# A change to a kernel

A Trainium2 kernel in raw Bass. Each change is traced through the code before it is run; then its result is given, and at the end why.

## The inputs

The reference program's inputs, by name, type and shape:

~~~text
L0_attn_x: float32 [4, 1024, 128]
L0_attn_log_A_real: float32 [128, 64]
L0_attn_A_imag: float32 [128, 64]
L0_attn_C_re: float32 [128, 64]
L0_attn_C_im: float32 [128, 64]
L0_attn_log_dt: float32 [128]
L0_attn_D: float32 [128]
L0_attn_ln_w: float32 [128]
L0_attn_ln_b: float32 [128]
L0_ffn_Wg: float32 [8, 128]
L0_ffn_W1: float32 [8, 341, 128]
L0_ffn_W2: float32 [8, 341, 128]
L0_ffn_W3: float32 [8, 128, 341]
L1_attn_W_query: float32 [128, 128]
L1_attn_W_key: float32 [128, 128]
L1_attn_W_value: float32 [128, 128]
L1_ffn_Wg: float32 [128, 8]
L1_ffn_bg: float32 [8]
L1_ffn_Wt: float32 [128, 1]
L1_ffn_bt: float32 [1]
L1_ffn_W1: float32 [8, 128, 512]
L1_ffn_b1: float32 [8, 512]
L1_ffn_W2: float32 [8, 512, 128]
L1_ffn_b2: float32 [8, 128]
~~~

## The kernel

This version passes the check below. Parts that the changes do not touch are left out, as marked.

~~~python
import math
from contextlib import ExitStack
import numpy as np
import concourse.bass as bass
from concourse import mybir
F32 = mybir.dt.float32
F32R = mybir.dt.float32r
ALU = mybir.AluOpType
ACT = mybir.ActivationFunctionType
AX = mybir.AxisListType
B, L, H = 4, 1024, 128
N = 64
P = 128
G = L // P
W = B * P
E = 8
# ... lines 17 to 22 left out
T = G * B
NC = (2 * B * L - E) // W + E
WA, WC = 2 * HID0, 2 * HID0 + J0 * P
assert NC % 2 == 1
GW = 10
# ... lines 28 to 30 left out
LO = 32
LAGS = 2 * LO
# ... lines 33 to 35 left out
C = 512
CT = C // P
M = C // P
# ... lines 39 to 48 left out
        self.sem, self.n = sem, 0
    def mark(self, instruction):
        instruction.then_inc(self.sem, 1)
        self.n += 1
        return self.n
def program(nc, x, state_params, log_dt, skip, ln_w, ln_b, wg0, w0, lag_row,
            dft_fwd, dft_inv, wqkv, wg1, gate_bias, w1_1, b1, w2_1, b2, out):
    ctx = ExitStack()
    with ctx:
        def sb(name, shape, dt=F32):
            return ctx.enter_context(nc.sbuf_tensor(name, shape, dt))
        def sem(name):
            return ctx.enter_context(nc.semaphore(name))
        kernel_dram = nc.dram_tensor("kernel_dram", (H, LO, LO), F32).ap()
        gates_dram = nc.dram_tensor("gates_dram", (T, E, P), F32).ap()
        x_slots = nc.dram_tensor("x_slots", (NC * W, H), F32).ap()
        y_slots = nc.dram_tensor("y_slots", (NC * W, H), F32).ap()
        WCOLS = 2 * E * HID1 + 3 * P + GW + 6
        w_hi = sb("w_hi", [P, WCOLS], F32R)
        w_lo = sb("w_lo", [P, WCOLS], F32R)
        xn = sb("xn", [P, G, W])
        acc = sb("acc", [P, G, W])
        gate2 = sb("gate2", [P, 2, T])
        slot = sb("slot", [P, 2, T], mybir.dt.int32)
# ... lines 73 to 88 stand in the diff
        b1_sb = sb("b1_sb", [P, E * J1])
        b2_sb = sb("b2_sb", [P, E])
        mid = sb("mid", [P, 6, 2 * B])
        mid_mv = sb("mid_mv", [P, 2, B, 2])
# ... lines 93 to 98 stand in the diff
        zeros = tmp("zeros", [P, W])
        before = tmp("before", [P, P])
# ... lines 101 to 108 left out
        kc = tmp("kc", [P, 2, 7, CH, LAGS])
# ... lines 110 to 122 left out
        hid_lo = tmp("hid_lo", [P, J0, W], F32R)
        yo = tmp("yo", [P, 2, 4, P])
# ... lines 125 to 130 stand in the diff
        khat = tmp("khat", [P, M, 4, P])
        xs = tmp("xs", [P, 2, W])
        xn1 = tmp("xn1", [P, 2, W])
        k_nat = z[:, 3, 0].rearrange("p a b -> p (a b)")
        k_t = z[:, 2, 0].rearrange("p a b -> p (a b)").rearrange("p (t h) -> p t h", h=P)
        phase.close()
        phase = ExitStack()
        xt1_hi = tmp("xt1_hi", [P, G, W], F32R)
# ... lines 139 to 151 stand in the diff
        hid1 = tmp("hid1", [P, 4, W])
        hid1_hi = tmp("hid1_hi", [P, 4, W], F32R)
# ... lines 154 to 162 left out
        ps = ctx.enter_context(nc.psum_tensor("ps", [P, 8, W], F32))
# ... lines 164 to 210 left out
        second_in = [sem(f"second_in{g}") for g in range(G)]
        kernel_in = sem("kernel_in")
# ... lines 213 to 218 stand in the diff
        k_t_copied = sem("k_t_copied")
        khat_mm = sem("khat_mm")
# ... lines 221 to 229 left out
        skip_done = sem("skip_done")
# ... lines 231 to 242 left out
        xt1_hi_done = sem("xt1_hi_done")
        xt1_lo_done = sem("xt1_lo_done")
        logits1_done = sem("logits1_done")
        logits1_read = sem("logits1_read")
        gates_out = sem("gates_out")
        gate_exp_done = sem("gate_exp_done")
        gate_soft = sem("gate_soft")
        gates1_done = sem("gates1_done")
        gates1_turned = sem("gates1_turned")
        gates1_copied = sem("gates1_copied")
        qkv_mm = sem("qkv_mm")
        qkv_hi_done = sem("qkv_hi_done")
        qkv_lo_done = sem("qkv_lo_done")
        s_done = sem("s_done")
# ... lines 257 to 262 stand in the diff
        pv_done = sem("pv_done")
        pv_copied = sem("pv_copied")
# ... lines 265 to 277 left out
        row_step = sem("row_step")
# ... lines 279 to 293 left out
        pieces1 = [(wqkv, lambda a: a.rearrange("p (k e) -> p k e", k=3), QKV, 3 * P), (wg1, lambda a: a, GATE1, GW)]
        for e in range(E):
# ... lines 296 to 310 stand in the diff
                sp.dma_start(xn[:, g, :].rearrange("p (b h) -> p b h", b=B),
                             x[:, g * P:(g + 1) * P, :].rearrange("b p h -> p b h")).then_inc(x_in[g], 16)
            sp.dma_start(small[:], state_params).then_inc(small_in, 16)
            for half in range(2):
                sp.dma_start(ks[half * N:(half + 1) * N, 0, :],
                             log_dt[half * HH:(half + 1) * HH].partition_broadcast(N)).then_inc(small_in, 16)
            sp.dma_start(consts[:], lag_row.partition_broadcast(P)).then_inc(small_in, 16)
# ... lines 318 to 320 left out
                         zeros[:].unsqueeze(1).broadcast_to((P, NC, W))).then_inc(zeros_out, 16)
            for n, (src, view, col, cols) in enumerate(pieces1):
# ... lines 323 to 334 stand in the diff
                    heads = half * HH + c * CH
                    sp.dma_start(kernel_dram[heads:heads + CH].rearrange("j m n -> m j n"),
                                 k_out[:, c % 2, half]).then_inc(k_stored[c % 2], 16)
# ... lines 338 to 366 left out
            all_chunks(sp, chunk_loads)
            y_store(NC - 1, 0)
# ... lines 369 to 374 stand in the diff
                    sp.wait_ge(x1_done, g - 1)
# ... lines 376 to 385 stand in the diff
            for e in range(4):
                gate1_load(0, e)
# ... lines 388 to 407 left out
        def _(pool):
            nc.gpsimd.memset(zeros[:], 0.0).then_inc(zeros_done, 1)
            nc.gpsimd.memset(ident[:], 0.0).then_inc(pool_step, 1)
# ... lines 411 to 413 left out
            nc.gpsimd.affine_select(out=ident[:], in_=ident[:], compare_op=ALU.not_equal, fill=1.0, base=0,
                                    pattern=[[-1, P]], channel_multiplier=1).then_inc(ident_done, 1)
            nc.gpsimd.affine_select(out=before[:], in_=before[:], compare_op=ALU.is_gt, fill=0.0, base=0,
                                    pattern=[[1, P]], channel_multiplier=-1).then_inc(ident_done, 1)
            for n, (_, _, col, cols) in enumerate(pieces1):
# ... lines 419 to 426 stand in the diff
            pool.wait_ge(slots_done, 3)
            for t in range(T):
# ... lines 429 to 449 left out
            for t in range(T):
                nc.gpsimd.indirect_dma_start(rows(acc, t), None, y_slots, of_slots(0, t)).then_inc(first_in, 16)
            pool.wait_ge(z_ready, M)
            def second_outputs(g):
# ... lines 454 to 459 stand in the diff
            for_batch = lambda a: a.rearrange("p (b h) -> p b h", b=B)
            def skip_term(g):
                nc.gpsimd.tensor_tensor(for_batch(xn[:, g]), for_batch(xn[:, g]), row(0), ALU.mult).then_inc(skip_done, 1)
            skip_term(0)
            for g in range(G):
# ... lines 465 to 467 left out
                nc.gpsimd.tensor_tensor(for_batch(xs[:, g % 2]), for_batch(xs[:, g % 2]), row(2), ALU.add).then_inc(xb_done, 1)
                if g + 1 < G:
# ... lines 470 to 475 stand in the diff
            w_next = [0]
            def weights(count):
                for n in range(w_next[0], min(w_next[0] + count, len(pieces1))):
                    _, _, col, cols = pieces1[n]
                    act_e.wait_ge(wst1_in[n % 2], 16 * (n // 2 + 1))
                    copy(w_hi[:, col:col + cols], wst1[:, n % 2, 0:cols]).then_inc(w1_hi_done, 1)
                    w_next[0] = n + 1
            act_e.wait_ge(stats_done, 1)
            nc.scalar.activation(rstd[:], mv[:, :, 1], ACT.Sqrt, bias=eps[:]).then_inc(root_done, 1)
            for g in range(G):
                act_e.wait_ge(xt_done, g + 1)
                copy(xt[:, g % 2], ps[:, g % 2]).then_inc(xt_copied, 1)
                weights(1)
            act_e.wait_ge(decay_done, 1)
            nc.scalar.activation(ks[:, 5], ks[:, 4], ACT.Tanh, scale=0.5).then_inc(trig_done, 1)
            nc.scalar.activation(ks[:, 6], ks[:, 4], ACT.Exp).then_inc(trig_done, 1)
            act_e.wait_ge(top2_done, 1)
            nc.scalar.activation(p2, m2, ACT.Exp).then_inc(top2_exp_done, 1)
            act_e.wait_ge(phase_done, 1)
# ... lines 495 to 497 left out
            def k_copy(c):
                for half in range(2):
                    act_e.wait_ge(k_mm_done, 2 * c + half + 1)
                    if c >= 2 and half == 0:
                        act_e.wait_ge(k_stored[c % 2], 32 * (c // 2))
                    copy(k_out[:, c % 2, half], ps[0:LO, 4 + 2 * (c % 2) + half].rearrange("p (a b) -> p a b", a=CH)).then_inc(k_copied, 1)
            for c in range(KC):
                s = c % 2
                act_e.wait_ge(decay_done, c + 2)
                nc.scalar.activation(kc[:, s, 3], kc[:, s, 3], ACT.Exp).then_inc(exp_done, 1)
                act_e.wait_ge(phase_done, c + 2)
                nc.scalar.activation(kc[:, s, 4], kc[:, s, 0], ACT.Sin, scale=TWO_PI).then_inc(sin_done, 1)
                nc.scalar.activation(kc[:, s, 5], kc[:, s, 0], ACT.Sin, scale=TWO_PI / 2).then_inc(sin_done, 1)
                act_e.wait_ge(sin_done, 3 * c + 2)
# ... lines 512 to 515 left out
            def up_high(q, k, s):
                act_e.wait_ge(wraw_in[s], (k + 1) * 16)
                copy(wc[:, s, 0, 0:WA], wraw[:, s, 0:WA]).then_inc(up_hi_done, 1)
            def down_high(q, s):
                if not (isinstance(q, int) and q < 2):
                    act_e.wait_ge(chunk_done, q - 1)
                copy(wc[:, s, 0, WA:WC], wraw[:, s, WA:WC]).then_inc(down_hi_done, 1)
            def input_high(q, s):
                act_e.wait_ge(xct_done, q + 1)
                copy(xct_hi[:, s], ps[:, 6]).then_inc(xct_hi_done, 1)
            def output_half(q, k, s):
                act_e.wait_ge(chunk_done, q + 1)
                act_e.wait_ge(y_stored[s], (k + 1) * 16)
                copy(yo[:, s], y_parts[:, :, 1]).then_inc(y_half_copied, 1)
            def chunk_act(q, k, s):
                for j in range(J0):
                    f, r = width0(j), (s + j) % 2
                    act_e.wait_ge(up_done, q * J0 + j + 1)
# ... lines 534 to 544 left out
            act_e.wait_ge(tables_done, 2 * KC)
            act_e.wait_ge(w1_lo_done, len(pieces1))
# ... lines 547 to 549 left out
            all_chunks(act_e, chunk_act)
            output_half(NC - 1, (NC - 1) // 2, 0)
            act_e.wait_ge(k_t_done, 1)
            for a in range(2):
                copy(k_t[:, 4 * a:4 * a + 4], ps[:, a].rearrange("p (t h) -> p t h", t=4)).then_inc(k_t_copied, 1)
            for m in range(M):
                act_e.wait_ge(khat_mm, m + 1)
                copy(khat[:, m].rearrange("p (c r) h -> p r c h", c=2),
                     ps[:, 4 + m].rearrange("p (r c h) -> p r c h", r=2, c=2)).then_inc(khat_copied, 1)
            def root(i, signal, wait):
                act_e.wait_ge(*wait)
                nc.scalar.activation(mid[:, 2 * i, 0:B], mid_mv[:, i, :, 1], ACT.Sqrt, bias=eps[:]).then_inc(signal, 1)
            def high_part(g):
                act_e.wait_ge(xt1_done, g + 1)
                copy(xt1_hi[:, g], ps[:, 4 + g % 2]).then_inc(xt1_hi_done, 1)
            for g in range(G):
                root(0, root1_done, (mid_stats, g + 1))
                if g >= 1:
# ... lines 568 to 577 stand in the diff
                    copy(turned_dst(pt_hi, n, a), turned_src(a)).then_inc(pt_hi_done, 1)
            def softmax_exp(n):
# ... lines 580 to 611 stand in the diff
                    nc.scalar.activation(hid1[:, u % 4], ps[:, u % 4], ACT.Gelu_apprx_tanh, bias=b1_sb[:, u:u + 1])
                    nc.scalar.activation(hid1_hi[:, u % 4], ps[:, u % 4], ACT.Gelu_apprx_tanh,
                                         bias=b1_sb[:, u:u + 1]).then_inc(hid1_done, 1)
            with act_e.Fori(0, G) as g:
                hidden1(g)
        @block.vector
        def _(dve):
            step = Tally(dve_step)
            need = lambda v: dve.wait_ge(dve_step, v)
            tt, ts, stt = nc.vector.tensor_tensor, nc.vector.tensor_scalar, nc.vector.scalar_tensor_tensor
            mul, add, sub = ALU.mult, ALU.add, ALU.subtract
# ... lines 623 to 625 left out
            def inverse_root(r, var, t):
                v = step.mark(nc.vector.reciprocal(r, r))
# ... lines 628 to 632 left out
                v = step.mark(ts(t, t, -0.5, 1.5, mul, add))
# ... lines 634 to 636 left out
            for g in range(G):
# ... lines 638 to 642 left out
                for b in range(B):
                    last = nc.vector.bn_aggr(mv[:, g * B + b], stats[:, (g % 2) * B + b])
            last.then_inc(stats_done, 1)
            dve.wait_ge(root_done, 1)
            inverse_root(rstd[:], mv[:, :, 1], newton[:])
            for g in range(G):
                for b in range(B):
                    t = g * B + b
                    v = nc.vector.tensor_scalar(xn[:, g, b * P:(b + 1) * P], xn[:, g, b * P:(b + 1) * P],
                                                mv[:, t, 0:1], rstd[:, t:t + 1], sub, mul)
# ... lines 653 to 659 left out
            v = step.mark(ts(X, X, 88.0, -87.0, ALU.min, ALU.max))
            need(v)
            v = step.mark(ts(NN, X, 1.0 / math.log(2.0), None, mul))
            need(v)
            v = step.mark(ts(NN, NN, MAGIC, MAGIC, add, sub))
# ... lines 665 to 669 left out
            v = step.mark(ts(PP, R, 1.0 / math.factorial(7), None, mul))
# ... lines 671 to 674 left out
            v = step.mark(ts(power, NN, 127.0, 2.0 ** 23, add, mul))
# ... lines 676 to 679 left out
            step.mark(ts(K(3), K(2), -1.0, None, mul))
# ... lines 681 to 684 left out
            step.mark(tt(K(10), K(9), th_hi[:].bitcast(F32), sub))
            v = step.mark(ts(K(11), th_hi[:].bitcast(F32), INV_2PI_HI, None, mul))
            need(v)
            v = step.mark(ts(K(12), K(11), MAGIC, MAGIC, add, sub))
            need(v)
            step.mark(tt(K(11), K(11), K(12), sub))
            v = step.mark(ts(K(13), K(10), INV_2PI_HI, None, mul))
# ... lines 692 to 696 left out
            v = step.mark(ts(K(15), K(14), MAGIC_13, MAGIC_13, add, sub))
            need(v)
            v = step.mark(tt(K(11), K(11), K(15), sub))
            need(v)
            v = step.mark(tt(K(16), K(11), K(13), add))
            step.mark(ts(K(12), K(14), MAGIC, MAGIC, add, sub))
            need(step.n)
            nc.vector.tensor_tensor(K(12), K(14), K(12), sub).then_inc(phase_done, 1)
            wide = lambda a: a.unsqueeze(2).broadcast_to((P, T, E))
            revb = rev.unsqueeze(1).broadcast_to((P, T, E))
# ... lines 707 to 723 left out
            tt(m2, m2, m1, sub).then_inc(top2_done, 1)
            tt(member, oh1, oh2, add).then_inc(member_done, 1)
            dve.wait_ge(top2_exp_done, 1)
            v = step.mark(ts(p1, p2, 1.0, None, add))
            need(v)
            v = step.mark(nc.vector.reciprocal(p1, p1))
# ... lines 730 to 739 left out
            src, dst, d = count_a, count_b, 1
            while d < T:
                need(step.n)
                step.mark(nc.vector.tensor_copy(dst[:, 0:d], src[:, 0:d]))
                step.mark(tt(dst[:, d:], src[:, d:], src[:, :T - d], add))
                src, dst, d = dst, src, 2 * d
            need(step.n)
            v = step.mark(tt(dst, src, in_tile, sub))
            R_ = lambda i: route[:, i]
            step.mark(ts(R_(0), src[:, T - 1], 1.0 / W, (W - 1) / 2.0 / W, mul, add))
# ... lines 750 to 779 left out
            ts(expert_of[:], expert_f[:], float(E - 1), None, ALU.min).then_inc(slots_done, 1)
# ... lines 781 to 820 left out
            def angles(c):
# ... lines 822 to 831 left out
                v1 = step.mark(tt(k(0), k(0), k(1), sub))
# ... lines 833 to 835 left out
                v1 = step.mark(ts(k(1), k(0), MAGIC, MAGIC, add, sub))
                need(v1)
                tt(k(0), k(0), k(1), sub).then_inc(phase_done, 1)
            def powers(c):
# ... lines 840 to 843 left out
                v1 = step.mark(ts(k(1), k(5), -2.0, 1.0, mul, add))
# ... lines 845 to 854 left out
                tt(g_(0), g_(0), g_(2), sub).then_inc(tables_done, 1)
                tt(g_(1), g_(1), g_(3), sub).then_inc(tables_done, 1)
# ... lines 857 to 861 left out
            def input_low(q, s):
                dve.wait_ge(xct_hi_done, q + 1)
                tt(xct_lo[:, s], ps[:, 6], xct_hi[:, s].bitcast(F32), sub).then_inc(xct_lo_done, 1)
            def down_low(q, s):
                dve.wait_ge(down_hi_done, q + 1)
                tt(wc[:, s, 1, WA:WC], wraw[:, s, WA:WC], wc[:, s, 0, WA:WC].bitcast(F32), sub).then_inc(down_lo_done, 1)
# ... lines 868 to 890 left out
            for half, (o_re, o_im) in enumerate(((sub, add), (add, sub))):
                m = slice(2 * half, 2 * half + 2)
# ... lines 893 to 895 left out
            for m in range(M):
# ... lines 897 to 910 left out
                tt(Z(0, 0), Z(0, 0), T_(0), sub)
                tt(Z(0, 1), Z(0, 1), T_(1), add)
                step.mark(tt(Z(1, 0), Z(1, 0), T_(2), sub))
                step.mark(tt(Z(1, 1), Z(1, 1), T_(3), add))
                step.mark(tt(T_(4), T_(4), T_(5), sub))
# ... lines 916 to 919 left out
            def moments(src, i, signal):
                for b in range(B):
                    v = step.mark(nc.vector.bn_stats(stats[:, b], src[:, b * P:(b + 1) * P]))
# ... lines 923 to 926 left out
            def normalise(dst, src, i, signal):
                inverse_root(mid[:, 2 * i, 0:B], mid_mv[:, i, :, 1], mid[:, 2 * i + 1, 0:B])
                for b in range(B):
                    c = slice(b * P, (b + 1) * P)
                    last = ts(dst[:, c], src[:, c], mid_mv[:, i, b, 0:1], mid[:, 2 * i, b:b + 1], sub, mul)
# ... lines 932 to 941 left out
            def layer0_sum(g):
# ... lines 943 to 946 left out
                for k, y in enumerate((acc, prod)):
                    if k:
                        need(v)
                    for b in range(B):
                        c = slice(b * P, (b + 1) * P)
# ... lines 952 to 960 left out
            def low1(g):
                dve.wait_ge(xt1_hi_done, g + 1)
                tt(xt1_lo[:, g], ps[:, 4 + g % 2], xt1_hi[:, g].bitcast(F32), sub).then_inc(xt1_lo_done, 1)
            for g in range(G):
# ... lines 965 to 968 left out
                if g >= 1:
                    low1(g - 1)
# ... lines 971 to 992 stand in the diff
                    tt(turned_dst(pt_lo, n, a), turned_src(a), turned_dst(pt_hi, n, a).bitcast(F32), sub).then_inc(pt_lo_done, 1)
# ... lines 994 to 999 stand in the diff
                need(v)
                v = step.mark(nc.vector.reduce_max(gs[:, 0], gw, AX.X))
                need(v)
                tt(gw, gw, per_token(0), sub).then_inc(gate_soft, 1)
            def gate_weights():
                dve.wait_ge(gate_exp_done, 2)
                step.mark(nc.vector.reduce_sum(gs[:, 0], gw, AX.X))
                v = step.mark(ts(thr, thr, THRESHOLD / 2, THRESHOLD / 2, mul, add))
                need(v)
                v = step.mark(nc.vector.reciprocal(gs[:, 0], gs[:, 0]))
# ... lines 1010 to 1012 left out
                v = step.mark(tt(gw, gw, thr.broadcast_to((P, T, E)), sub))
                need(v)
                v = step.mark(ts(gw, gw, 0.0, None, ALU.max))
# ... lines 1016 to 1018 left out
                v = step.mark(ts(gs[:, 1], gs[:, 0], 0.0, None, ALU.is_equal))
# ... lines 1020 to 1022 left out
                v = step.mark(nc.vector.reciprocal(gs[:, 0], gs[:, 0]))
# ... lines 1024 to 1046 stand in the diff
                stt(part1[:, e % 2], ps[:, 4 + e % 2], b2_sb[:, e:e + 1], gate_row1[:, e % 4], add, mul).then_inc(part1_done, 1)
            def join1(g, e):
                a = acc[:, bass.ds(g, 1), :].rearrange("p a w -> p (a w)")
# ... lines 1050 to 1058 left out
            def hidden1(g, first=False, last=False):
                for u in range(UN1):
                    e, j = divmod(u, J1)
                    dve.wait_ge(hid1_done, g * UN1 + u + 1)
                    tt(hid1_lo[:, u % 4], hid1[:, u % 4], hid1_hi[:, u % 4].bitcast(F32), sub).then_inc(hid1_lo_done, 1)
                    if not (first and e == 0):
                        to, ex = (g, e - 1) if e else (g - 1, E - 1)
                        if j == 2:
                            weigh1(to, ex)
                        if j == 3:
# ... lines 1069 to 1075 stand in the diff
            hidden1(G - 1, last=True)
            weigh1(G - 1, E - 1)
# ... lines 1078 to 1080 left out
        def _(pe):
            mm = nc.tensor.matmul
            def three(dst, a_hi, a_lo, b_hi, b_lo, first=True, last=True):
                mm(dst, a_lo, b_hi, start=first, stop=False)
                mm(dst, a_hi, b_lo, start=False, stop=False)
                return mm(dst, a_hi, b_hi, start=False, stop=last)
# ... lines 1087 to 1094 left out
            for g in range(G):
                pe.wait_ge(xn_ready, g + 1)
                for b in range(B):
                    last = nc.tensor.transpose(ps[:, g % 2, b * P:(b + 1) * P], xn[:, g, b * P:(b + 1) * P], ident[:])
# ... lines 1099 to 1107 left out
            for c in range(KC):
# ... lines 1109 to 1111 left out
                for half in range(2):
                    states = slice(half * N, (half + 1) * N)
                    for h in range(CH):
                        o = ps[0:LO, 4 + 2 * (c % 2) + half, h * LO:(h + 1) * LO]
# ... lines 1116 to 1118 left out
            def turn_inputs(q, k, s):
                pe.wait_ge(xc_in[s], (k + 1) * 16)
                for t in range(4):
                    last = nc.tensor.transpose(ps[:, 6, t * P:(t + 1) * P], xc[:, s, t], ident[:])
                last.then_inc(xct_done, 1)
            def up(s, j):
                f, r = width0(j), (s + j) % 2
                for bank, col in ((r, 0), (2 + r, HID0)):
                    w = slice(col + j * P, col + j * P + f)
                    last = three(ps[0:f, bank], wc[:, s, 0, w], wc[:, s, 1, w], xct_hi[:, s], xct_lo[:, s])
# ... lines 1129 to 1165 left out
            for t in range(G):
                last = nc.tensor.transpose(ps[:, t // 4, (t % 4) * P:(t % 4 + 1) * P], k_nat[:, t * P:(t + 1) * P], ident[:])
# ... lines 1168 to 1189 left out
            def logits1(g):
                pe.wait_ge(xt1_lo_done, g + 1)
                for b in range(B):
                    c = slice(b * P, (b + 1) * P)
                    o = ps[:, 6, (g * B + b) * GW:(g * B + b + 1) * GW]
                    w = slice(GATE1, GATE1 + GW)
                    last = three(o, xt1_hi[:, g, c], xt1_lo[:, g, c], w_hi[:, w], w_lo[:, w])
                last.then_inc(logits1_done, 1)
            def turn1(g):
                pe.wait_ge(xn1_done, g + 1)
                for b in range(B):
                    last = nc.tensor.transpose(ps[:, 4 + g % 2, b * P:(b + 1) * P], xn1[:, g % 2, b * P:(b + 1) * P], ident[:])
# ... lines 1202 to 1204 left out
            for g in range(G):
                c, t = divmod(g, CT)
# ... lines 1207 to 1215 left out
                        logits1(g - 2)
                    turn1(g - 1)
# ... lines 1218 to 1263 stand in the diff
                        pe.wait_ge(pt_lo_done, 2 * n - 1 + a)
                    for t in range(4):
# ... lines 1266 to 1289 stand in the diff
                three(ps[:, u % 4], w_hi[:, w], w_lo[:, w], xh, xl).then_inc(up1_done, 1)
            def down1(g, u):
                e, j = divmod(u, J1)
                pe.wait_ge(hid1_lo_done, g * UN1 + u + 1)
                w = slice(E * HID1 + u * P, E * HID1 + (u + 1) * P)
                last = three(ps[:, 4 + e % 2], w_hi[:, w], w_lo[:, w], hid1_hi[:, u % 4], hid1_lo[:, u % 4],
                             first=(j == 0), last=(j == J1 - 1))
                if j == J1 - 1:
                    last.then_inc(expert1_done, 1)
            def turn_out(g):
                if g >= 2:
                    pe.wait_ge(added_done, g - 1)
                for b in range(B):
                    last = nc.tensor.transpose(ps[:, 6 + g % 2, b * P:(b + 1) * P], acc[:, g, b * P:(b + 1) * P], ident[:])
                last.then_inc(final_done, 1)
            def experts1(g, last):
                for u in range(UN1):
# ... lines 1307 to 1309 left out
                    if last and u % J1 == 0 and u // J1 >= 1:
                        pe.wait_ge(join1_done, (u // J1) * E)
# ... lines 1312 to 1318 stand in the diff
                experts1(g, False)
            experts1(G - 1, True)
            pe.wait_ge(join1_done, G * E)
            turn_out(G - 1)
def kernel(**inputs):
# ... lines 1324 to 1328 left out
    out = nc.dram_tensor("out", (B, L, H), F32, kind="ExternalOutput").ap()
    program(nc, out=out, **aps)
    return run_bass_kernel_spmd(nc, [arrays], core_ids=[0]).results[0]["out"]
def layout(a):
    def by_state(p):
        return p.reshape(2, HH, N).transpose(0, 2, 1).reshape(P, HH)
    freq = np.concatenate([np.arange(0, C, 2), np.arange(1, C, 2)]) + 0.5
    angle = 2 * np.pi * np.outer(np.arange(C), freq) / (2 * C)
    dft = np.stack([np.cos(angle), -np.sin(angle)]).astype(np.float32)
    fwd = dft.reshape(2, CT, P, C).transpose(2, 1, 0, 3)
    inv = dft.transpose(0, 2, 1).reshape(2, M, P, C).transpose(2, 1, 0, 3)
    d = dict(
        x=a["L0_attn_x"],
        state_params=np.stack([by_state(a["L0_attn_" + n]) for n in ("log_A_real", "A_imag", "C_re", "C_im")], 1),
        log_dt=a["L0_attn_log_dt"], skip=a["L0_attn_D"], ln_w=a["L0_attn_ln_w"], ln_b=a["L0_attn_ln_b"],
# ... lines 1344 to 1352 left out
        gate_bias=np.pad(np.concatenate([a["L1_ffn_bg"], a["L1_ffn_bt"]]), (0, GW - E - 1)),
        w1_1=a["L1_ffn_W1"],
        b1=a["L1_ffn_b1"].reshape(E * J1, P).T,
        w2_1=a["L1_ffn_W2"],
        b2=a["L1_ffn_b2"].T,
    )
    return {n: np.ascontiguousarray(v) for n, v in d.items()}
~~~

## The check

Each version is built for the chip and then run in the instruction-level simulator with its race detector on. The run must end, and the outputs must be finite and agree with the reference within bounds. A version can fail by a data race, a semaphore race, a deadlock, NaN or inf, wrong values, a read of memory that it has not written, or a refusal by the build. The simulator fills memory that was never written with NaN and refuses most reads of bytes that still belong to an earlier tile.

## Change 1, to the kernel above

~~~diff
--- before.py
+++ after.py
@@ -73,16 +73,9 @@
         expert_of = sb("expert_of", [P, NC], mybir.dt.int32)
         ident = sb("ident", [P, P])
         stats = sb("stats", [P, 2 * B, 6])
-        mv = sb("mv", [P, G * B, 2])
-        rstd = sb("rstd", [P, G * B])
-        newton = sb("newton", [P, G * B])
         eps = sb("eps", [P, 1])
-        consts = sb("consts", [P, LAGS + E])
-        lagv = consts[:, 0:LAGS]
-        rev = consts[:, LAGS:LAGS + E]
         gates = sb("gates", [P, G * B, E])
-        gates_t = sb("gates_t", [P, 2, P])
-        vec_rows = sb("vec_rows", [P, 3, P])
+        gates_t = gates[:].rearrange("p (a t) e -> p a (t e)", a=2)
         bias1 = sb("bias1", [P, GW])
         gl = sb("gl", [P, G * B, GW])
         gs = sb("gs", [P, 2, G * B])
@@ -93,6 +86,12 @@
         phase = ExitStack()
         def tmp(name, shape, dt=F32):
             return phase.enter_context(nc.sbuf_tensor(name, shape, dt))
+        mv = tmp("mv", [P, G * B, 2])
+        rstd = tmp("rstd", [P, G * B])
+        newton = tmp("newton", [P, G * B])
+        consts = tmp("consts", [P, LAGS + E])
+        lagv = consts[:, 0:LAGS]
+        rev = consts[:, LAGS:LAGS + E]
         xt = tmp("xt", [P, 2, W])
         wst1 = tmp("wst1", [P, 2, 512])
         wg0_sb = tmp("wg0_sb", [P, E])
@@ -125,6 +124,7 @@
         phase.close()
         phase = ExitStack()
         fwd = tmp("fwd", [P, CT, 2, C])
+        vec_rows = tmp("vec_rows", [P, 3, P])
         prod = tmp("prod", [P, 8, W])
         inv = tmp("inv", [P, M, 2, C])
         z = tmp("z", [P, M, 2, 2, W])
@@ -139,13 +139,15 @@
         xt1_lo = tmp("xt1_lo", [P, G, W], F32R)
         attention = phase
         phase = ExitStack()
-        qk_hi = tmp("qk_hi", [P, 2, L], F32R)
-        qk_lo = tmp("qk_lo", [P, 2, L], F32R)
+        q_hi = tmp("q_hi", [P, 2, L], F32R)
+        q_lo = tmp("q_lo", [P, 2, L], F32R)
+        k_hi = tmp("k_hi", [P, L], F32R)
+        k_lo = tmp("k_lo", [P, L], F32R)
         v_hi = tmp("v_hi", [P, G, P], F32R)
         v_lo = tmp("v_lo", [P, G, P], F32R)
         prob = tmp("prob", [P, 2, L])
-        pt_hi = tmp("pt_hi", [P, G, C], F32R)
-        pt_lo = tmp("pt_lo", [P, G, C], F32R)
+        pt_hi = tmp("pt_hi", [P, 2, G, 2 * P], F32R)
+        pt_lo = tmp("pt_lo", [P, 2, G, 2 * P], F32R)
         sm = tmp("sm", [P, 2, 4])
         phase.close()
         phase = ExitStack()
@@ -213,6 +215,7 @@
         fwd_in = sem("fwd_in")
         inv_in = sem("inv_in")
         rows_in = sem("rows_in")
+        biases_in = sem("biases_in")
         xs_in0 = sem("xs_in0")
         xs_in1 = sem("xs_in1")
         k_t_done = sem("k_t_done")
@@ -257,6 +260,7 @@
         max_done = sem("max_done")
         exp1_done = sem("exp1_done")
         prob_done = sem("prob_done")
+        inverse_done = sem("inverse_done")
         pt_done = sem("pt_done")
         pt_hi_done = sem("pt_hi_done")
         pt_lo_done = sem("pt_lo_done")
@@ -296,15 +300,25 @@
             pieces1.append((w1_1[e], lambda a: a, e * HID1, HID1))
             pieces1.append((w2_1[e].rearrange("(j f) d -> f j d", j=J1), lambda a: a.rearrange("p (j d) -> p j d", j=J1),
                             E * HID1 + e * HID1, HID1))
-        def qkv_dst(qk, v, i):
-            return qk[:, i // 2, (i % 2) * C:(i % 2 + 1) * C] if i < 4 else v[:, 4 * (i - 4):4 * (i - 3)]
+        def qkv_piece(m):
+            if m < 4:
+                return 0, m
+            b, i = divmod(m - 4, 6)
+            return (b, 4 + i) if i < 2 else (b + 1, i - 2)
+        def qkv_after(n):
+            m = 4 + 6 * (n // G) + n % G - 1
+            return m if 1 <= n % G <= 6 and m < 6 * B else None
+        def qkv_dst(m, q, k, v):
+            b, i = qkv_piece(m)
+            half = slice((i % 2) * C, (i % 2 + 1) * C)
+            return q[:, b % 2, half] if i < 2 else k[:, half] if i < 4 else v[:, 4 * (i - 4):4 * (i - 3)]
+        def qkv_src(m):
+            bank = ps[:, (7, 4, 5, 2)[m] if m < 4 else 7]
+            return bank if qkv_piece(m)[1] < 4 else bank.rearrange("p (t e) -> p t e", t=4)
         def turned_dst(pt, n, a):
-            return pt[:, 4 * a:4 * a + 4, (n % 4) * P:(n % 4 + 1) * P]
+            return pt[:, n // 2 % 2, 4 * a:4 * a + 4, (n % 2) * P:(n % 2 + 1) * P]
         def turned_src(a):
             return ps[:, 4 + a].rearrange("p (t j) -> p t j", t=4)
-        def qkv_src(n):
-            bank = ps[:, 6 + n % 2]
-            return bank if n % 6 < 4 else bank.rearrange("p (t e) -> p t e", t=4)
         @block.sync
         def _(sp):
             for g in range(G):
@@ -323,12 +337,9 @@
                 if n >= 2:
                     sp.wait_ge(w1_lo_done, n - 1)
                 sp.dma_start(view(wst1[:, n % 2, 0:cols]), src).then_inc(wst1_in[n % 2], 16)
-            sp.dma_start(vec_rows[:, 0], skip.partition_broadcast(P)).then_inc(rows_in, 16)
-            sp.dma_start(vec_rows[:, 1], ln_w.partition_broadcast(P)).then_inc(rows_in, 16)
-            sp.dma_start(vec_rows[:, 2], ln_b.partition_broadcast(P)).then_inc(rows_in, 16)
-            sp.dma_start(bias1[:], gate_bias.partition_broadcast(P)).then_inc(rows_in, 16)
-            sp.dma_start(b1_sb[:], b1).then_inc(rows_in, 16)
-            sp.dma_start(b2_sb[:], b2).then_inc(rows_in, 16)
+            sp.dma_start(bias1[:], gate_bias.partition_broadcast(P)).then_inc(biases_in, 16)
+            sp.dma_start(b1_sb[:], b1).then_inc(biases_in, 16)
+            sp.dma_start(b2_sb[:], b2).then_inc(biases_in, 16)
             for c in range(KC):
                 sp.wait_ge(k_copied, 2 * c + 2)
                 for half in range(2):
@@ -369,6 +380,9 @@
             sp.wait_ge(chunk_done, NC)
             sp.dma_start(k_nat, kernel_dram.rearrange("h m n -> h (m n)")).then_inc(kernel_in, 16)
             sp.dma_start(fwd[:], dft_fwd).then_inc(fwd_in, 16)
+            sp.dma_start(vec_rows[:, 0], skip.partition_broadcast(P)).then_inc(rows_in, 16)
+            sp.dma_start(vec_rows[:, 1], ln_w.partition_broadcast(P)).then_inc(rows_in, 16)
+            sp.dma_start(vec_rows[:, 2], ln_b.partition_broadcast(P)).then_inc(rows_in, 16)
             sp.dma_start(inv[:], dft_inv).then_inc(inv_in, 16)
             for g in range(G):
                 if g >= 2:
@@ -376,10 +390,10 @@
                 sp.dma_start(xs[:, g % 2].rearrange("p (b h) -> p b h", b=B),
                              x[:, g * P:(g + 1) * P, :].rearrange("b p h -> p b h")).then_inc(xs_in[g % 2], 16)
             sp.wait_ge(gates1_copied, 1)
-            sp.dma_start(gates_dram.rearrange("(a t) e p -> (t e) a p", a=2), gates_t[:]).then_inc(gates_out, 16)
+            sp.dma_start(gates_dram.rearrange("(a t) e p -> (t e) a p", a=2), gates_t).then_inc(gates_out, 16)
             sp.wait_ge(gates_out, 16)
             sp.wait_ge(up1_done, 1)
-            sp.wait_ge(pv_copied, 2 * B)
+            sp.wait_ge(pv_copied, B * G // 2)
             def gate1_load(g, e):
                 src = gates_dram[bass.ds(g * B, B), e, :].partition_broadcast(P)
                 sp.dma_start(gate_row1[:, e % 4, :].rearrange("p (b t) -> p b t", b=B), src).then_inc(gate1_in[e % 4], 16)
@@ -419,8 +433,6 @@
                 pool.wait_ge(w1_hi_done, n + 1)
                 nc.gpsimd.tensor_tensor(w_lo[:, col:col + cols], wst1[:, n % 2, 0:cols],
                                         w_hi[:, col:col + cols].bitcast(F32), ALU.subtract).then_inc(w1_lo_done, 1)
-            pool.wait_ge(rows_in, 96)
-            nc.gpsimd.tensor_scalar(vec_rows[:, 0], vec_rows[:, 0], 1.0, None, ALU.add).then_inc(row_step, 1)
             of_slots = lambda k, t: bass.IndirectOffsetOnAxis(ap=slot[:, k, t:t + 1], axis=0)
             rows = lambda a, t: a[:, t // B, (t % B) * P:(t % B + 1) * P]
             pool.wait_ge(zeros_out, 16)
@@ -454,6 +466,8 @@
                 for t in range(g * B, (g + 1) * B):
                     nc.gpsimd.indirect_dma_start(rows(prod, t), None, y_slots, of_slots(1, t)).then_inc(second_in[g], 16)
             second_outputs(0)
+            pool.wait_ge(rows_in, 48)
+            nc.gpsimd.tensor_scalar(vec_rows[:, 0], vec_rows[:, 0], 1.0, None, ALU.add).then_inc(row_step, 1)
             pool.wait_ge(x_hat_done, M)
             pool.wait_ge(row_step, 1)
             row = lambda i: vec_rows[:, i].unsqueeze(1).broadcast_to((P, B, P))
@@ -470,6 +484,9 @@
                     second_outputs(g + 1)
                 pool.wait_ge(norm1_done, g + 1)
                 nc.gpsimd.tensor_tensor(for_batch(xn[:, g]), for_batch(xn[:, g]), row(1), ALU.mult).then_inc(scaled_done, 1)
+            for n in range(B * G):
+                pool.wait_ge(inverse_done, n + 1)
+                nc.gpsimd.tensor_scalar(prob[:, n % 2], prob[:, n % 2], sm[:, n % 2, 3:4], None, ALU.mult).then_inc(prob_done, 1)
         @block.scalar
         def _(act_e):
             copy = lambda dst, src: nc.scalar.activation(dst, src, ACT.Copy)
@@ -568,10 +585,9 @@
                     high_part(g - 1)
                 root(1, root2_done, (mid_stats2, g + 1))
             high_part(G - 1)
-            def qkv_high(n):
-                b, i = divmod(n, 6)
-                act_e.wait_ge(qkv_mm, n + 1)
-                copy(qkv_dst(qk_hi, v_hi, i), qkv_src(n)).then_inc(qkv_hi_done, 1)
+            def qkv_high(m):
+                act_e.wait_ge(qkv_mm, m + 1)
+                copy(qkv_dst(m, q_hi, k_hi, v_hi), qkv_src(m)).then_inc(qkv_hi_done, 1)
             def turned_high(n):
                 for a in range(2):
                     act_e.wait_ge(pt_done, 2 * n + a + 1)
@@ -580,32 +596,32 @@
                 act_e.wait_ge(max_done, n + 1)
                 nc.scalar.activation(prob[:, n % 2], ps[:, 2 * (n % 2):2 * (n % 2) + 2].rearrange("p a w -> p (a w)"), ACT.Exp,
                                      bias=sm[:, n % 2, 1:2], scale=SCALE, accum_out=sm[:, n % 2, 2:3]).then_inc(exp1_done, 1)
-            for i in range(6):
-                qkv_high(i)
+            def attended(k):
+                act_e.wait_ge(pv_done, k + 1)
+                b, t = divmod(2 * k, G)
+                copy(acc[:, t:t + 2, b * P:(b + 1) * P], ps[:, 6, 0:2 * P].rearrange("p (t j) -> p t j", t=2)).then_inc(pv_copied, 1)
+            for m in range(4):
+                qkv_high(m)
             softmax_exp(0)
+            softmax_exp(1)
             for n in range(B * G):
-                if n == 2:
+                if n == 1:
                     act_e.wait_ge(gate_soft, 1)
                     nc.scalar.activation(gl[:, :, 0:E], gl[:, :, 0:E], ACT.Exp).then_inc(gate_exp_done, 1)
                     nc.scalar.activation(gl[:, :, E:E + 1], gl[:, :, E:E + 1], ACT.Tanh, scale=0.5).then_inc(gate_exp_done, 1)
-                if n == 5:
+                turned_high(n)
+                if n == 4:
                     act_e.wait_ge(gates1_turned, 1)
-                    copy(gates_t[:], ps[:, 7, 0:2 * P].rearrange("p (a t) -> p a t", a=2)).then_inc(gates1_copied, 1)
-                b, jt = divmod(n, G)
-                turned_high(n)
-                if n + 1 < B * G:
-                    softmax_exp(n + 1)
-                if jt == G - 2 and b + 1 < B:
-                    for i in range(4):
-                        qkv_high(6 * (b + 1) + i)
-                if jt % 4 == 3:
-                    jb = jt // 4
-                    act_e.wait_ge(pv_done, 2 * b + jb + 1)
-                    copy(acc[:, 4 * jb:4 * jb + 4, b * P:(b + 1) * P],
-                         ps[:, 6].rearrange("p (t j) -> p t j", t=4)).then_inc(pv_copied, 1)
-                    if jb == 1 and b + 1 < B:
-                        for i in range(4, 6):
-                            qkv_high(6 * (b + 1) + i)
+                    copy(gates_t, ps[:, 7, 0:2 * P].rearrange("p (a t) -> p a t", a=2)).then_inc(gates1_copied, 1)
+                if n + 2 < B * G:
+                    softmax_exp(n + 2)
+                if n % G == 1 and n >= G:
+                    attended(n // 2 - 1)
+                if qkv_after(n) is not None:
+                    qkv_high(qkv_after(n))
+                if n % 2 == 1 and n >= 3 and n % G != 1:
+                    attended(n // 2 - 1)
+            attended(B * G // 2 - 1)
             def hidden1(g):
                 for u in range(UN1):
                     act_e.wait_ge(up1_done, g * UN1 + u + 1)
@@ -971,22 +987,19 @@
                 layer0_sum(g)
             second_norm(G - 1)
             low1(G - 1)
-            def qkv_low(n):
-                i = n % 6
-                dve.wait_ge(qkv_hi_done, n + 1)
-                tt(qkv_dst(qk_lo, v_lo, i), qkv_src(n), qkv_dst(qk_hi, v_hi, i).bitcast(F32), sub).then_inc(qkv_lo_done, 1)
+            def qkv_low(m):
+                dve.wait_ge(qkv_hi_done, m + 1)
+                tt(qkv_dst(m, q_lo, k_lo, v_lo), qkv_src(m), qkv_dst(m, q_hi, k_hi, v_hi).bitcast(F32), sub).then_inc(qkv_lo_done, 1)
             def row_max(n):
                 s = n % 2
                 dve.wait_ge(s_done, n + 1)
                 v = step.mark(nc.vector.reduce_max(sm[:, s, 0:1], ps[:, 2 * s:2 * s + 2].rearrange("p a w -> p (a w)"), AX.X))
                 need(v)
                 ts(sm[:, s, 1:2], sm[:, s, 0:1], -SCALE, None, mul).then_inc(max_done, 1)
-            def probabilities(n):
+            def inverse_sum(n):
                 s = n % 2
                 dve.wait_ge(exp1_done, n + 1)
-                v = step.mark(nc.vector.reciprocal(sm[:, s, 3:4], sm[:, s, 2:3]))
-                need(v)
-                ts(prob[:, s], prob[:, s], sm[:, s, 3:4], None, mul).then_inc(prob_done, 1)
+                nc.vector.reciprocal(sm[:, s, 3:4], sm[:, s, 2:3]).then_inc(inverse_done, 1)
             def turned_low(n):
                 for a in range(2):
                     dve.wait_ge(pt_hi_done, 2 * n + a + 1)
@@ -994,6 +1007,7 @@
             gw, thr = gl[:, :, 0:E], gl[:, :, E:E + 1]
             per_token = lambda i: gs[:, i].unsqueeze(2).broadcast_to((P, T, E))
             def gate_logits():
+                dve.wait_ge(biases_in, 48)
                 dve.wait_ge(logits1_done, G)
                 v = step.mark(tt(gl[:], ps[:, 6, 0:T * GW].rearrange("p (t e) -> p t e", e=GW),
                                  bias1[:].unsqueeze(1).broadcast_to((P, T, GW)), add))
@@ -1024,23 +1038,21 @@
                 need(v)
                 tt(gates[:], gw, per_token(0), mul).then_inc(gates1_done, 1)
             gate_logits()
-            for i in range(6):
-                qkv_low(i)
+            for m in range(4):
+                qkv_low(m)
             row_max(0)
+            row_max(1)
+            inverse_sum(0)
             for n in range(B * G):
                 if n == 3:
                     gate_weights()
-                b, jt = divmod(n, G)
-                probabilities(n)
                 if n + 1 < B * G:
-                    row_max(n + 1)
+                    inverse_sum(n + 1)
                 turned_low(n)
-                if jt == G - 2 and b + 1 < B:
-                    for i in range(4):
-                        qkv_low(6 * (b + 1) + i)
-                if jt == G - 1 and b + 1 < B:
-                    for i in range(4, 6):
-                        qkv_low(6 * (b + 1) + i)
+                if n + 2 < B * G:
+                    row_max(n + 2)
+                if qkv_after(n) is not None:
+                    qkv_low(qkv_after(n))
             def weigh1(g, e):
                 dve.wait_ge(gate1_in[e % 4], 16 * (2 * g + e // 4 + 1))
                 dve.wait_ge(expert1_done, g * E + e + 1)
@@ -1069,7 +1081,7 @@
                             join1(to, ex)
                     if last and j == 1 and e >= 1:
                         add_final(e - 1)
-            dve.wait_ge(pv_copied, 2 * B)
+            dve.wait_ge(pv_copied, B * G // 2)
             hidden1(0, first=True)
             with dve.Fori(1, G - 1) as g:
                 hidden1(g)
@@ -1218,46 +1230,34 @@
             logits1(G - 2)
             turn1(G - 1)
             logits1(G - 1)
-            def qkv(n):
-                b, i = divmod(n, 6)
-                if n >= 2:
-                    pe.wait_ge(qkv_lo_done, n - 1)
-                bank = ps[:, 6 + n % 2]
+            def qkv(m):
+                b, i = qkv_piece(m)
+                if m >= 4:
+                    pe.wait_ge(qkv_lo_done, m)
+                src = qkv_src(m)
                 cols = slice(b * P, (b + 1) * P)
                 if i < 4:
                     w = slice(QKV + (i // 2) * P, QKV + (i // 2 + 1) * P)
                     gr = slice(4 * (i % 2), 4 * (i % 2) + 4)
-                    last = three(bank.rearrange("p (t j) -> p t j", t=4), w_hi[:, w], w_lo[:, w],
+                    last = three(src.rearrange("p (t j) -> p t j", t=4), w_hi[:, w], w_lo[:, w],
                                  xt1_hi[:, gr, cols], xt1_lo[:, gr, cols])
                 else:
                     w = slice(QKV + 2 * P, QKV + 3 * P)
                     for t in range(4):
                         gr = 4 * (i - 4) + t
-                        last = three(bank[:, t * P:(t + 1) * P], xt1_hi[:, gr, cols], xt1_lo[:, gr, cols], w_hi[:, w], w_lo[:, w])
+                        last = three(src[:, t], xt1_hi[:, gr, cols], xt1_lo[:, gr, cols], w_hi[:, w], w_lo[:, w])
                 last.then_inc(qkv_mm, 1)
             def scores(n):
-                jt = n % G
-                pe.wait_ge(qkv_lo_done, 6 * (n // G) + 4)
+                b, jt = divmod(n, G)
+                pe.wait_ge(qkv_lo_done, 4 + 6 * b if jt >= 4 or b == 0 else 3 + 6 * b)
                 if n >= 2:
                     pe.wait_ge(exp1_done, n - 1)
                 j = slice(jt * P, (jt + 1) * P)
                 for a in range(2):
                     i = slice(a * C, (a + 1) * C)
-                    last = three(ps[:, 2 * (n % 2) + a], qk_hi[:, 1, j], qk_lo[:, 1, j], qk_hi[:, 0, i], qk_lo[:, 0, i])
+                    last = three(ps[:, 2 * (n % 2) + a], k_hi[:, j], k_lo[:, j], q_hi[:, b % 2, i], q_lo[:, b % 2, i])
                 last.then_inc(s_done, 1)
-            pe.wait_ge(gate_soft, 1)
-            for i in range(6):
-                qkv(i)
-            scores(0)
-            scores(1)
-            for n in range(B * G):
-                if n == 4:
-                    pe.wait_ge(gates1_done, 1)
-                    flat = gates[:].rearrange("p t e -> p (t e)")
-                    for a in range(2):
-                        last = nc.tensor.transpose(ps[:, 7, a * P:(a + 1) * P], flat[:, a * P:(a + 1) * P], ident[:])
-                    last.then_inc(gates1_turned, 1)
-                b, jt = divmod(n, G)
+            def turn_probabilities(n):
                 pe.wait_ge(prob_done, n + 1)
                 for a in range(2):
                     if n >= 1:
@@ -1266,24 +1266,41 @@
                         last = nc.tensor.transpose(ps[:, 4 + a, t * P:(t + 1) * P],
                                                    prob[:, n % 2, (4 * a + t) * P:(4 * a + t + 1) * P], ident[:])
                     last.then_inc(pt_done, 1)
-                if jt == G - 2 and b + 1 < B:
-                    pe.wait_ge(pv_copied, 2 * b + 1)
-                    pe.wait_ge(gates1_copied, 1)
-                    for i in range(4):
-                        qkv(6 * (b + 1) + i)
+            def attend(k, half):
+                pe.wait_ge(pt_lo_done, 4 * k + 4)
+                pe.wait_ge(qkv_lo_done, 4 + 6 * (2 * k // G) + 1 + half)
+                if k and half == 0:
+                    pe.wait_ge(pv_copied, k)
+                for t in range(4 * half, 4 * half + 4):
+                    last = three(ps[:, 6, 0:2 * P], v_hi[:, t], v_lo[:, t], pt_hi[:, k % 2, t], pt_lo[:, k % 2, t],
+                                 first=(t == 0), last=(t == G - 1))
+                if half:
+                    last.then_inc(pv_done, 1)
+            pe.wait_ge(gate_soft, 1)
+            for m in range(4):
+                qkv(m)
+            scores(0)
+            scores(1)
+            for n in range(B * G):
+                turn_probabilities(n)
                 if n + 2 < B * G:
                     scores(n + 2)
-                if jt % 4 == 3:
-                    pe.wait_ge(pt_lo_done, 2 * n + 2)
-                    pe.wait_ge(qkv_lo_done, 6 * (b + 1) + (4 if jt == G - 1 and b + 1 < B else 0))
-                    for t in range(G):
-                        last = three(ps[:, 6], v_hi[:, t], v_lo[:, t], pt_hi[:, t], pt_lo[:, t],
-                                     first=(t == 0), last=(t == G - 1))
-                    last.then_inc(pv_done, 1)
-                    if jt == G - 1 and b + 1 < B:
-                        pe.wait_ge(pv_copied, 2 * b + 2)
-                        for i in range(4, 6):
-                            qkv(6 * (b + 1) + i)
+                if n == 4:
+                    pe.wait_ge(gates1_done, 1)
+                    pe.wait_ge(qkv_lo_done, 7)
+                    flat = gates[:].rearrange("p t e -> p (t e)")
+                    for a in range(2):
+                        last = nc.tensor.transpose(ps[:, 7, a * P:(a + 1) * P], flat[:, a * P:(a + 1) * P], ident[:])
+                    last.then_inc(gates1_turned, 1)
+                    pe.wait_ge(gates1_copied, 1)
+                if n % G == 1 and n >= G:
+                    attend(n // 2 - 1, n % 2)
+                if qkv_after(n) is not None:
+                    qkv(qkv_after(n))
+                if n >= 2 and n % G != 1:
+                    attend(n // 2 - 1, n % 2)
+            attend(B * G // 2 - 1, 0)
+            attend(B * G // 2 - 1, 1)
             def up1(g, u):
                 xh, xl = (t[:, bass.ds(g, 1), :].rearrange("p a w -> p (a w)") for t in (xt1_hi, xt1_lo))
                 w = slice(u * P, (u + 1) * P)
@@ -1312,7 +1329,7 @@
                         turn_out(u // J1 - 1)
             pe.wait_ge(w1_lo_done, len(pieces1))
             pe.wait_ge(exp1_done, B * G)
-            pe.wait_ge(pv_copied, 2 * B)
+            pe.wait_ge(pv_copied, B * G // 2)
             for u in range(3):
                 up1(0, u)
             with pe.Fori(0, G - 1) as g:
~~~

### Trace

1. Hunks in order.
 - `mv`, `rstd`, `newton`, `consts` leave persistent SBUF for the first `tmp` phase. `gates_t` becomes a view of `gates`. `vec_rows` [P,3,P] moves into the convolution phase, between `fwd` and `prod`.
 - `qk_hi/lo` split into `q_*` (two slots) and `k_*`. `pt_*` becomes two slots of [G, 2P].
 - New semaphores `biases_in` and `inverse_done`. New helpers `qkv_piece`, `qkv_after`, `qkv_dst`, `qkv_src` (banks 7, 4, 5, 2, then 7).
 - SP: bias loads count on `biases_in`. The three row loads come after `fwd`. The `pv_copied` target becomes B*G//2.
 - Pool: the `row_step` addition moves later. A new loop scales `prob`.
 - ACT, DVE, PE: the attention loop is reordered, and PV output is in column halves of bank 6.

2. `gates_t` aliasing. Does the ACT copy overwrite gates that are still needed? `gates` is [P,32,8], and the view is [P,2,128], the same 256 values. PE reads both halves, `gates1_turned` follows the last transpose, and ACT waits for it before `copy(gates_t, ...)`. SP waits for `gates1_copied`. The overwrite closes for layer 1.

3. First QKV pieces, m=0..3, in banks 7, 4, 5, 2. `pe.wait_ge(gate_soft, 1)` follows `low1(G-1)` on DVE, so the reads of banks 4 and 5 by `low1` precede in DVE order, and the logits in bank 6 have been read. `scores(1)` takes banks 2 and 3, and waits for `qkv_lo_done` 4, which covers m=3 in bank 2. This closes.

4. Score inputs across batches. `qkv_after(1..6)` gives m=4..9: V of batch 0, then Q, Q, K, K of batch 1. At n=5, `scores(7)` precedes `qkv(8)` on PE; at n=6, `scores(8)` needs count 9, that is m=0..8, and m=8 was issued at n=5. `scores(7)` uses the second K half, which m=9 replaces only after it on PE. Q of the next batch goes to the other slot. No cycle: ACT, DVE and PE all treat `qkv_after(n)` after the turn of n.

5. `prob` and `sm`. Pool waits for `inverse_done` n+1 and increments `prob_done`; PE waits for it, then transposes. `softmax_exp(n+2)` follows `turned_high(n)`, hence `pt_done`, hence the scaling. `inverse_sum(n+2)` runs after `turned_low(n)`, so Pool has read `sm[:, n%2, 3]`. Operands are in SBUF, legal for GpSimd. This closes.

6. `pt` slots. `attended(0)` is at n=3 and slot 0 is rewritten at n=4. `attended(3)` is at n=9; its slot 1 is rewritten at n=10. The last trip leaves `attended(15)` after the loop, 16 increments in all, matching B*G//2 = 16. Bank 7 at n=4: `qkv_lo_done` 7 frees m=6 before the gate transposes, and `gates1_copied` frees them before m=7. This closes.

7. `vec_rows` load. SP issues three loads, 48 on `rows_in`; Pool waits for 48, adds 1.0 to row 0, then waits `row_step`. Biases count 48 on `biases_in`, awaited in `gate_logits`. `b1_sb` users on ACT, for example, come later through the chain of `gate_soft`. The written-before-read side closes.

8. `vec_rows` lifetime. What shares its bytes next? From the phase base: `fwd` is 4·2·512·4 = 16384 bytes per partition, so `vec_rows` is at 16384..17920 and `prod` starts at 17920. After `phase.close()` the next phase begins with `xt1_hi`, 8·512·4 = 16384 bytes, then `xt1_lo`, 16384 bytes at 16384..32768. The two phases start after the same live tensors: everything between is `phase.close()` and `phase = ExitStack()`. With freed space reused from the same base, `xt1_lo[:, 0]` is 16384..18432 and contains all of `vec_rows`. Before the change that slot lay exactly over `prod[:, 0]`, which `layer0_sum(0)` has consumed by then.

9. Is `vec_rows` dead when `xt1_lo[:, 0]` is written? The write is in `low1(0)`: `tt(xt1_lo[:, g], ps[:, 4 + g % 2], ...)`, called in the DVE loop at `if g >= 1: low1(g - 1)`, so on trip g=1. Its wait is `xt1_hi_done` 1, from ACT's `high_part(0)`, also on ACT's trip 1. Neither waits for the Pool loop to finish.
 Pool reads rows on every trip: `row(2)` in the `xs` addition, `row(1)` after `norm1_done`, and `row(0)` in `skip_term`. Its last `row(1)` read is at g=7, `norm1_done` 8.

10. Could all norms run before `low1(0)`, making the read set finish first? ACT's loop has `root(0, root1_done, (mid_stats, g + 1))`, then `high_part(g - 1)`, then `root(1, ...)`. The square root for trip 2 is issued after `high_part(0)`. PE likewise issues `turn1(g - 1)` within its loop over g. So norms and low parts are interleaved, and Pool's scaling for later trips follows the overwrite.

11. Is some read unordered against that write? Pool's `xs` addition at g=2 uses `row(2)`. The printed feed for it is SP's load after `wait_ge(x1_done, g - 1)`, value 1, a release concerning trip 0. Nothing printed makes the addition wait for `low1(0)`, and nothing printed makes `low1(0)` wait for it. Lines 465-467, ahead of the addition, and 965-968 are left out. Even if they ordered these particular pairs, the reads at g=3..7 would meet `xt1_lo` residues in place of the LayerNorm rows. Order alone cannot repair the content.

12. Does the shift hurt `prod` too? `prod[:, g]` is at 17920+2048g; `xt1_lo[:, g]` covers 16384+2048g..18432+2048g, which is the tail of `prod[:, g-1]` and the first 512 bytes of `prod[:, g]`. Both are read by `layer0_sum` up to g before `low1(g)`. That closes; only the rows are lost.

13. First-phase moves. `mv`, `rstd`, `newton` are last used in layer-0 normalisation and `consts` in routing and kernel angles. The guards of the following phase's loads are in left-out lines, so no finding rests on them.

14. Weighing. The attention reordering holds at its counts. The fault is `vec_rows` under `xt1_lo[:, 0]`: DVE writes it on trip 1 while Pool needs it to trip 7. Wrong rows follow on any schedule, but the race detector should meet the unordered Pool read and DVE write first. The forecast is a data race in SBUF, with wrong values as the second possibility.

Verdict before the run: it fails with a data race (chance of passing: 6 in 100).

### Result

The version failed with a data race.

~~~text
RaceCondition: Single-core race (core 0)
WRITE(xt1_lo) without proper synchronization with prior op READ(vec_rows) which is Pool instruction #231, but this WRITE is only synchronized with Pool instructions through #230.
Prior Instruction I-855 :  PL TensorTensor out=[dt.float32@xn_set+1024:[[4096, 128], [1, 512]]] in=[dt.float32@xn_set+1024:[[4096, 128], [1, 512]], dt.float32@vec_rows_set:[[384, 128], [0, 4], [1, 128]]] op=AluOpType.mult  update:S[skip_done]++1
Current Instruction I-2483 : DVE TensorTensor wait:S[xt1_hi_done]>=1 out=[dt.float32r@xt1_lo_set:[[4096, 128], [1, 512]]] in=[dt.float32@ps_set+2048:[[4096, 128], [1, 512]], dt.float32@xt1_hi_set:[[4096, 128], [1, 512]]] op=AluOpType.subtract  update:S[xt1_lo_done]++1
~~~

## Trying a fix

Steps 8 to 11 found this fault: Pool instruction #231, the `skip_done` multiply `I-855`, reads `vec_rows`, while DVE `I-2483` writes `xt1_lo[:, 0]` in `low1(0)`. The rows need bytes untouched until Pool's last trip; after `prod` they meet only `q_hi`.

~~~diff
--- before.py
+++ after.py
@@ -125,6 +125,6 @@
         phase = ExitStack()
         fwd = tmp("fwd", [P, CT, 2, C])
+        prod = tmp("prod", [P, 8, W])
         vec_rows = tmp("vec_rows", [P, 3, P])
-        prod = tmp("prod", [P, 8, W])
         inv = tmp("inv", [P, M, 2, C])
         z = tmp("z", [P, M, 2, 2, W])
~~~

`fwd` and `prod` fill exactly the 32768 bytes that `xt1_hi` and `xt1_lo` reuse, so `vec_rows` falls under `q_hi`, written only after `gate_soft`, likely behind every Pool row read. The phase total and the addresses from `inv` on stay put. The remaining risks are a first-phase tensor still live under the rows' new bytes, and the reordered attention loop, which may hide a second fault although its counts agree. Chance of passing: 82 in 100.

The patched version passed the check.

The pass confirms the cure: the rows leave `xt1_lo`'s bytes. It proves no reordered attention hunk alone, and the patched version was not run on a chip. The rows still share bytes in the convolution phase, as the change intended. "they meet only `q_hi`" is false: `hid1` later starts at the same bytes. The forecast's "likely behind every Pool row read" guessed at left-out lines; that order rests on the race detector's pass, not on printed code.

## Why change 1 failed

The rule, from the message: a write to reused bytes must be ordered after every earlier read of them, on whichever engine that read runs. Before the change `vec_rows` was persistent, with bytes of its own, so no later tensor could cover it.

A chip would be harmed (not run): the Trainium skill's architecture page calls unsynchronised access by independent engines a real hazard, and later trips read the overwritten rows anyway.

The trace in hindsight. The forecast before the first run was right. Step 8 decided it, with the overlap; step 9 found the writer, exactly as reported. Step 11 examined the `xs` addition at g=2 as its example; the message names another Pool read, `skip_term(2)` on `row(0)` (`xn_set+1024` is 2·512 elements), a kind of read that step 9 had listed. Steps 11 and 13 touched left-out lines: the message settles that these do not order the reported pair, and the patched version, which keeps the move of `mv`, `rstd`, `newton` and `consts`, settles step 13 for the simulator. Step 1 is inexact in two places: `qkv_dst` and `qkv_src` existed before and were rewritten, and every PV result uses the same columns 0 to 2P of bank 6, since `half` splits the sum over `t` and not the columns. The finding does not rest on either. Step 14's wrong values were never reached, since the race ended the run first; with the rows moved, the patched version does not have them.

To carry over. When a persistent buffer moves into a phase whose bytes are reused, add up its offset, find every later tensor that overlaps it, even in part, and check that each write to the shared bytes is ordered after the moved buffer's reads of them on every engine. Check likewise that the buffer's own first write comes after the last use of the tensors that held those bytes before.
